# A change to a kernel

A Trainium2 kernel in raw Bass for eight cores. Each change is traced through the code before it is run; then its result is given, and at the end why.

## The inputs

From the reference program:

~~~python
kernel_name = 'mk_decoder_postln_d2_seqx_r8_44b737'
~~~

The reference program's inputs, by name, type and shape, before any split over the cores:

~~~text
x: float32 [32, 64, 256]
ctx_1024: float32 [32, 64, 128]
mask_BxS2_bf1: bool [32, 64]
L0_attn_Wq: float32 [256, 256]
L0_attn_Wk: float32 [16, 256]
L0_attn_Wv: float32 [16, 256]
L0_attn_Wo: float32 [256, 256]
L0_xattn_Wq: float32 [256, 2048]
L0_xattn_Wk: float32 [128, 2048]
L0_xattn_Wv: float32 [128, 2048]
L0_xattn_Wo: float32 [2048, 256]
L0_xattn_gq: float32 [128]
L0_xattn_gk: float32 [128]
L0_ffn_w_gate: int8 [256, 1024]
L0_ffn_w_up: int8 [256, 1024]
L0_ffn_w_down: int8 [1024, 256]
L0_ffn_s_gate: float32 [1024]
L0_ffn_s_up: float32 [1024]
L0_ffn_s_down: float32 [256]
L1_attn_Wq_c: float32 [256, 64]
L1_attn_Wq_up: float32 [64, 2048]
L1_attn_Wk: float32 [256, 128]
L1_attn_Wv: float32 [256, 128]
L1_attn_W_comp: float32 [4096, 128]
L1_attn_q_norm_w: float32 [128]
L1_attn_k_norm_w: float32 [128]
L1_attn_sink: float32 [16]
L1_attn_Wg: float32 [4, 512, 256]
L1_attn_Wo: float32 [1024, 256]
L1_xattn_Wq: float32 [256, 2048]
L1_xattn_Wk: float32 [128, 1024]
L1_xattn_Wv: float32 [128, 1024]
L1_xattn_Wo: float32 [2048, 256]
L1_ffn_wq_gate: int32 [704, 256]
L1_ffn_s_gate: float32 [704]
L1_ffn_wq_up: int32 [704, 256]
L1_ffn_s_up: float32 [704]
L1_ffn_wq_down: int32 [256, 704]
L1_ffn_s_down: float32 [256]
~~~

## The kernel

This version passes the check below. Parts that the changes do not touch are left out, as marked.

~~~python
from contextlib import ExitStack
import concourse.bass as bass
from concourse import mybir
F32 = mybir.dt.float32
BF16 = mybir.dt.bfloat16
F32R = mybir.dt.float32r
I32 = mybir.dt.int32
I8 = mybir.dt.int8
U8 = mybir.dt.uint8
ALU = mybir.AluOpType
ACT = mybir.ActivationFunctionType
AX = mybir.AxisListType
NCORES = 8
P = 128
B, T, D = 32, 64, 256
CB = B // NCORES
CN = CB * T
NT = CN // P
KD = D // P
H, HD = 16, 128
NP = H // 2
NU = H // 4
KV = 8
NB = 4
W1 = T + NB
NEG = -1e30
LN_EPS = 1e-5
FF0 = 1024 // P
# ... lines 29 to 35 stand in the diff
    turned0, valued0 = (lambda p: [("vt0", p)] if p < NP else []), (lambda p: [("v0", p, j) for j in both])
    early = [("k0", i) for i in range(8)] + turned0(0) + turned0(1)
    for p in range(NP - 1):
        early += valued0(p) + turned0(p + 2)
# ... lines 40 to 50 stand in the diff
    for n, name in enumerate(steps):
        b = KEY_BANK[name] if name in KEY_BANK else threes[name] if name in threes else (0, 1, 7)[n % 3] if n < len(early) else n % 2
        uses[b] = uses.get(b, 0) + 1
# ... lines 54 to 59 stand in the diff
    def count(self, ins):
        ins.then_inc(self.sem, 1)
        self.n += 1
        return self.n
    def then(self, ins):
        self.eng.wait_ge(self.sem, self.count(ins))
def build(nc, a, out):
    ctx = ExitStack()
    step_no = {name: n for name, (n, _, _) in STEP_AT.items()}
    with ctx:
        def sb(name, shape, dt=F32):
            return ctx.enter_context(nc.sbuf_tensor(name, shape, dt))
        def sem(name):
            return ctx.enter_context(nc.semaphore(name))
# ... lines 74 to 77 left out
        def view(region, at, *shape):
            n = 1
            for s in shape:
                n *= s
            v = region[:, at:at + n]
            if len(shape) == 2:
                v = v.rearrange("p (a b) -> p a b", b=shape[1])
            if len(shape) == 3:
                v = v.rearrange("p (a b c) -> p a b c", b=shape[1], c=shape[2])
            return v
# ... lines 88 to 95 left out
        first = sb("first", [P, 800])
        early = sb("early", [P, 456])
        late = sb("late", [P, 828])
        Y = sb("Y", [P, NT, D])
        VT = sb("VT", [P, 2, 2 * CN])
        Eflat = sb("E", [P, 2 * 8 * W1])
        PT = sb("PT", [P, 1024])
        OT = sb("OT", [P, 2048])
        HL, HLr = two_types("HL", 2048)
        small = sb("small", [P, 640])
        identb = sb("identb", [P, P], BF16)
# ... lines 107 to 112 stand in the diff
        sinkneg = sb("sinkneg", [P, H])
        sinkexp = sb("sinkexp", [P, H])
        sink8 = sb("sink8", [P, NU, 8])
        sinkexp8 = sb("sinkexp8", [P, NU, 8])
        rq = sb("rq", [P, NU, 8])
        kss, krs0 = sb("kss", [P, NT, H]), sb("krs0", [P, NT, H])
        mx, sm, rs = sb("mx", [P, 8]), sb("sm", [P, 8]), sb("rs", [P, 8])
        cb = sb("cb", [P, 2, 8, NB + 1])
        csum, cinv = sb("csum", [P, 8]), sb("cinv", [P, 8])
        bst = sb("bst", [P, NT, 6])
# ... lines 123 to 129 stand in the diff
        keep, blockmask, cols = view(late, 0, T), view(late, 64, NB), view(late, 68, 40)
        cos1, sin1, turn1 = view(late, 108, T), view(late, 172, T)[0:64], view(late, 236, T)
        sd0, sd1, sinkB = view(late, 300, D), view(late, 556, D), view(late, 812, H)
# ... lines 133 to 138 left out
        x1v_w, x1o_w, x1k_w, up_w = view(S1, 0, KV, HD), view(S1, 1024, H, D), view(S1, 5120, KV, HD), view(S1, 6144, NU, 4, P)
        f1_f32, f1_tail = view(S1, 0, 4096), view(S1, 4096, D)
# ... lines 141 to 144 left out
        kraw, qT = view(S5, 0, NT, H, HD), view(S5, 0, H, CN)
# ... lines 146 to 154 left out
        qcT, keysT, vals = view(S7, 0, CN), view(S7, 256, CB, W1), view(S7, 528, CB, HD)
        l1t1, l1t2, l1k = (view(S7, 1040 + CN * j, CN) for j in range(3))
        rotA, rotB = view(S7, 1808, 2, 2 * CN), view(S7, 2832, 2, 2 * CN)
        keysS = view(S7, 5136, CB, W1)
        x1q_hi = view(S7r, 1040, KD, H * HD)
        ckv, ckt, kwB = view(S7, 3856, HD)[0:16], view(S7, 3984, HD)[0:16], view(S7, 4112, HD)[0:16]
# ... lines 161 to 166 stand in the diff
        PT0, OT0 = view(PT, 0, 512), view(PT, 512, 2, P)
        PTx = PT[:].rearrange("p (s q t m) -> p s q t m", s=2, q=2, t=NT)
        PTl = PT[:].rearrange("p (q t l m) -> p q t l m", q=2, t=NT, l=2)
        E64 = Eflat[:, 0:2 * 8 * T].rearrange("p (r g k) -> p r g k", r=2, k=T)
        E = Eflat[:].rearrange("p (r g k) -> p r g k", r=2, k=W1)
# ... lines 172 to 174 left out
        f1_parts = ((f1g, f1_raw[0], slice(0, P), (slice(None), slice(0, FF1N))),
# ... lines 176 to 179 left out
        (d_x, d_first, d_early, d_a0, d_a0o, d_xv, d_xq, d_const, d_f0, d_l1, d_l1o, d_up, d_comp, d_x1, d_kw, d_x1q, d_f1, d_ck, d_out) = (
            sem("d_" + n) for n in ("x", "first", "early", "a0", "a0o", "xv", "xq", "const", "f0", "l1", "l1o", "up", "comp", "x1", "kw",
                                    "x1q", "f1", "ck", "out"))
        d_xk, d_xo = [sem(f"d_xk{i}") for i in range(2)], [sem(f"d_xo{i}") for i in range(2)]
        v_own, a_own, g_own = sem("v_own"), sem("a_own"), sem("g_own")
        const_v, const_g, const_a = sem("const_v"), sem("const_g"), sem("const_a")
        step_mm, step_free = sem("step_mm"), {b: sem(f"step_free{b}") for b in (0, 1, 4, 5, 7)}
        xt_psum, xt_ready = sem("xt_psum"), sem("xt_ready")
        y_done, y_read, ln_var, ln_log, ln_std, ln_done = (sem(n) for n in ("y_done", "y_read", "ln_var", "ln_log", "ln_std", "ln_done"))
        a0_w, a0_qmm, a0_kmm, a0_vmm, a0_q, a0_k, a0_vbd, a0_kbd = (
# ... lines 190 to 196 stand in the diff
        f_xhi, f_xlo, f_mm, f_silu, f_hid, f_hhi, f_hlo, f_down = (
            [sem(f"f{i}_{n}") for i in range(2)] for n in ("xhi", "xlo", "mm", "silu", "hid", "hhi", "hlo", "down"))
        (l_qcmm, l_qc, l_kmm, l_kcp, l_vmm, l_ckmm, l_cksum, l_ksq, l_ksum, l_kln, l_krs, l_keys, l_v, l_ckss, l_ckln, l_ckrs, l_ckv, l_ckT) = (
            sem("l_" + n) for n in ("qcmm", "qc", "kmm", "kcp", "vmm", "ckmm", "cksum", "ksq", "ksum", "kln", "krs", "keys", "v", "ckss", "ckln",
                                    "ckrs", "ckv", "ckT"))
        class Unit:
            s_done = s_free = z_ready = tanh = exp = cz = cexp = p_ready = t_done = pt_ready = v_done = ot_a = ot_v = o_done = None
        def unit(n, *more):
            U = Unit()
            U.s_done, U.s_free, U.exp, U.p_ready, U.t_done, U.pt_ready, U.o_done = (
                sem(f"{n}_{w}") for w in ("s_done", "s_free", "exp", "p_ready", "t_done", "pt_ready", "o_done"))
            return U, [sem(f"{n}_{w}") for w in more]
# ... lines 209 to 211 left out
        U4, _ = unit("xa1")
        def scale_bank(n):
            return (3, 7, 6)[n]
        def score_bank3(u):
            return 4 if u == 1 else 2
        def bank(i, n=512):
            return ps[:, i, 0:n]
        def step_bank(*step):
            return STEP_AT[step][1]
        def wait_copied(eng, *step):
            _, b, use = STEP_AT[step]
            eng.wait_ge(step_free[b], use)
# ... lines 224 to 226 left out
        def _(sp):
# ... lines 228 to 244 left out
            sp.wait_ge(step_mm, step_no["v0", NP - 1, 1] + 1)
# ... lines 246 to 249 left out
            sp.wait_ge(step_mm, step_no["q0", NP - 1] + 1)
            load(S2[:], a["x1_q"], d_x1q)
            sp.wait_ge(U1.s_done, NU)
# ... lines 253 to 255 left out
            sp.wait_ge(l_ckv, 1)
            for b in range(CB):
                sp.dma_start(vals[T:W1, b, :], ckv[NB * b:NB * b + NB, :]).then_inc(d_ck, 16)
            sp.wait_ge(step_mm, step_no["v1", NP - 1, 1] + 1)
# ... lines 260 to 268 left out
        def _(g):
            order = Order(g, g_own)
            g.memset(ones[:], 1.0).then_inc(const_g, 1)
# ... lines 272 to 277 stand in the diff
                g.tensor_tensor(kbd[:, b, :].rearrange("p (h k) -> p h k", k=T),
                                k0T[:, b * T:(b + 1) * T].unsqueeze(1).broadcast_to([P, 8, T]),
# ... lines 280 to 313 left out
        def _(pe):
            mm = pe.matmul
            issued = []
            def step(*name):
# ... lines 318 to 320 left out
                _, b, use = STEP_AT[name]
                if use >= 2:
                    pe.wait_ge(step_free[b], use - 1)
# ... lines 324 to 330 left out
            def cross_keys0(i):
# ... lines 332 to 337 left out
                mm(bank(b), ctxT[:, t * P:(t + 1) * P], xk_w[:, q * 512:(q + 1) * 512], start=True, stop=True).then_inc(step_mm, 1)
# ... lines 339 to 350 left out
            def values_out(vo, p, half, o_w, slot, shared):
                b = step(vo, p, half)
                wait_copied(pe, "vt" + vo[1], slot)
                for j in range(2):
                    for l in range(2):
                        s = 2 * half + j
                        x = VT[:, slot % 2, (p % 2 if shared else l) * CN + s * T:(p % 2 if shared else l) * CN + (s + 1) * T]
                        last = mm(ps[64 * l:64 * l + 64, b, j * D:(j + 1) * D], x, o_w[:, 2 * p + l, :], start=True, stop=True,
                                  skip_group_check=True)
                last.then_inc(step_mm, 1)
# ... lines 361 to 371 left out
            def turned1(gr):
                if gr == 0:
                    pe.wait_ge(d_x1, 16)
                values_turned("vt1", gr, x1v_w)
            def values1_pair(p):
                for half in range(2):
                    values_out("v1", p, half, x1o_w, p // 2, True)
# ... lines 379 to 383 left out
            def queries(name, i, w):
                b = step(name, i)
                for l in range(2):
                    h = 2 * i + l
                    for k in range(KD):
# ... lines 389 to 407 stand in the diff
                    mm(bank(b), identb[:], vmaskb[:].rearrange("p q t l k -> p (q t l k)"), start=True, stop=False, skip_group_check=True)
                for q in range(2):
# ... lines 410 to 428 left out
            def weigh_pairs(U, L, u):
                pe.wait_ge(U.pt_ready, u + 1)
                if u == 0:
                    pe.wait_ge(y_read, L + 1)
                for q in range(2):
                    for t in range(NT):
                        for j in range(2):
                            last = mm(ps[64 * j:64 * j + 64, 6, t * D:(t + 1) * D], PTx[:, u % 2, q, t, j * T:(j + 1) * T],
                                      VO[:, 2 * u + q, 2 * t + j, :], start=u == 0 and q == 0 and t == 0, stop=u == NU - 1 and q == 1,
                                      skip_group_check=True)
                last.then_inc(y_done if u == NU - 1 else U.o_done, 1)
# ... lines 440 to 466 left out
            for i in range(2):
                for k in range(KD):
                    last = mm(ps[:, 5, i * CN:(i + 1) * CN], a0q_w[:, k, i * P:(i + 1) * P], XT[:, k, :], start=k == 0, stop=k == 1,
                              skip_group_check=True)
# ... lines 471 to 508 left out
            wait_copied(pe, *max((n for n in STEPS[:STEPS.index(("q0", 0))] if step_bank(*n) == 7), key=STEPS.index))
# ... lines 510 to 513 left out
            def score1(u):
                for i in (2 * u, 2 * u + 1):
                    wait_copied(pe, "kt0", i)
                    wait_copied(pe, "q0", i)
# ... lines 518 to 520 left out
            for i in range(NP):
                queries("q0", i, xq_w)
# ... lines 523 to 529 stand in the diff
                    score1(1)
                    query_scales(0)
# ... lines 532 to 538 stand in the diff
                turn_pairs(U1, u)
                weigh_pairs(U1, 1, u - 1)
            weigh_pairs(U1, 1, NU - 1)
            turned1(0)
            turned1(1)
            values1_pair(0)
# ... lines 545 to 547 left out
            def ffn(i, weights):
# ... lines 549 to 554 left out
                for j in range(nj + 2):
# ... lines 556 to 566 left out
                    if j >= 2:
                        q, m = j - 2, sizes[j - 2]
                        pe.wait_ge(f_hhi[i], q + 1)
                        if q == 0:
                            pe.wait_ge(y_read, L + 1)
                        for n, (h, w) in enumerate(downs):
                            if h is h_lo:
                                pe.wait_ge(f_hlo[i], q + 1)
                            for t in range(NT):
                                last = mm(Yp[:, t, :], h[0:m, q % 2, t * P:(t + 1) * P], w[2][0:m, q, :],
                                          start=n == 0 and q == 0 and t == 0, stop=n == len(downs) - 1 and q == nj - 1,
                                          skip_group_check=True)
# ... lines 579 to 581 left out
            turned1(2)
            for p in (2, 3):
# ... lines 584 to 590 stand in the diff
                for j in range(2):
                    last = mm(ps[64 * j:64 * j + 64, 2, 0:CN], cq_w[:, k, :], XT[:, k, :], start=k == 0, stop=k == 1, skip_group_check=True)
            last.then_inc(l_qcmm, 1)
            for k in range(KD):
                last = mm(ps[:, 3, 0:CN], k1_w[:, k, :], XT[:, k, :], start=k == 0, stop=k == 1)
# ... lines 596 to 602 stand in the diff
                if u >= 2:
                    pe.wait_ge(U3.s_free, u)
# ... lines 605 to 614 left out
            def values3():
                for b in range(CB):
                    for k in range(KD):
                        last = mm(ps[0:64, 4, b * P:(b + 1) * P], XT[:, k, b * T:(b + 1) * T], v1_w[:, k, :], start=k == 0, stop=k == 1,
                                  skip_group_check=True)
                last.then_inc(l_vmm, 1)
                pe.wait_ge(l_ksq, 1)
                mm(ps[:, 2, 0:CN], ones[:], l1k, start=True, stop=True).then_inc(l_ksum, 1)
            def rope_pair(u):
                qr, qp = step("qr", u), step("qp", u)
                for a in range(2):
                    first = mm(ps[:, qr, a * CN:(a + 1) * CN], up_w[0:64, u, a, :], qcT[0:64, :], start=True, stop=True, skip_group_check=True)
                    second = mm(ps[:, qp, a * CN:(a + 1) * CN], up_w[64:P, u, a, :], qcT[64:P, :], start=True, stop=True, skip_group_check=True)
                first.then_inc(step_mm, 1)
                second.then_inc(step_mm, 1)
            def plain(u):
                qn = step("qn", u)
                for a in range(2):
                    last = mm(ps[:, qn, a * CN:(a + 1) * CN], up_w[0:64, u, 2 + a, :], qcT[0:64, :], start=True, stop=True, skip_group_check=True)
                last.then_inc(step_mm, 1)
# ... lines 635 to 664 stand in the diff
                    for h in range(4):
                        last = mm(ps[:, 7, half * CN:(half + 1) * CN], wg_w[:, 4 * u + h, half * P:(half + 1) * P], OTu[:, u % 2, :, h, :],
                                  start=h == 0, stop=h == 3, skip_group_check=True)
                last.then_inc(g_mm, 1)
            def project(u):
                pe.wait_ge(g_cp, u + 1)
                if u == 0:
                    pe.wait_ge(y_read, 4)
                for half in range(KD):
                    for t in range(NT):
# ... lines 675 to 684 stand in the diff
                    for t in range(NT):
# ... lines 686 to 698 stand in the diff
                        last = mm(o, vals[0:W1, 2 * t + j, :], PTl[0:W1, :, t, :, j * T:(j + 1) * T], start=True, stop=True,
                                  skip_group_check=True)
                last.then_inc(U3.v_done, 1)
                if u + 2 < NU:
# ... lines 703 to 752 left out
        def _(act):
            act_ = act.activation
            def step_copy(dst, step):
                n, b, _ = STEP_AT[step]
                act.wait_ge(step_mm, n + 1)
                act_(dst, bank(b), ACT.Copy).then_inc(step_free[b], 1)
            def xt_copy(n):
                act.wait_ge(xt_psum, n)
# ... lines 761 to 776 stand in the diff
                act_(e0[:, u % 2, :], e0[:, u % 2, :], ACT.Exp, scale=0.25).then_inc(U0.exp, 1)
            def raw_keys(i):
# ... lines 779 to 783 left out
            act_(q0T.rearrange("p a n -> p (a n)"), bank(5), ACT.Copy).then_inc(a0_q, 1)
# ... lines 785 to 790 left out
            for u in range(4):
# ... lines 792 to 794 left out
                act_(PT0, bank(3), ACT.Copy).then_inc(U0.pt_ready, 1)
                for p in (2 * u, 2 * u + 1):
                    if p < NP - 1:
                        values_copy("v0", p, 1)
                    if p + 2 < NP:
                        step_copy(VT[:, p % 2, :], ("vt0", p + 2))
                    if p == 2 * u and u + 2 < 4:
# ... lines 802 to 808 stand in the diff
                n, b, _ = STEP_AT["kt0", i]
                act.wait_ge(step_mm, n + 1)
                act_(kT0[:, 2 * i:2 * i + 2, :].rearrange("p h n -> p (h n)"), bank(b), ACT.Copy, scale=gqk_c).then_inc(step_free[b], 1)
# ... lines 812 to 814 left out
            ln_rstd(0)
            values_copy("v0", NP - 1, 1)
# ... lines 817 to 831 stand in the diff
                act_(E64[:, u % 2], E64[:, u % 2], ACT.Exp, scale=HD ** -0.5).then_inc(U.exp, 1)
            def turned_pairs(U, u):
                act.wait_ge(U.t_done, u + 1)
                if u >= 2:
                    act.wait_ge(U.o_done, u - 1)
                act_(PTx[:, u % 2].rearrange("p q t m -> p (q t m)"), bank(2 + u % 2), ACT.Copy).then_inc(U.pt_ready, 1)
# ... lines 838 to 850 stand in the diff
            for u in (2, 3):
                turned_pairs(U1, u)
            turned1(0)
            turned1(1)
# ... lines 855 to 858 left out
            def ffn(i, sg, xt_no, L):
# ... lines 860 to 864 left out
                act_(x_hi.rearrange("p k n -> p (k n)"), bank(7), ACT.Copy).then_inc(f_xhi[i], 1)
                for j in range(nj + 1):
                    if j < nj:
# ... lines 868 to 871 left out
                        act_(silu_b[0:m, j % 2, :], ps[0:m, 2 + j % 2, 0:CN], ACT.Silu, scale=sg[0:m, j:j + 1]).then_inc(f_silu[i], 1)
                    if j >= 1:
# ... lines 874 to 877 left out
                        act_(h_hi[0:m, (j - 1) % 2, :], silu_b[0:m, (j - 1) % 2, :], ACT.Copy).then_inc(f_hhi[i], 1)
                act.preload_act_table_set("natural_log_exp_and_others")
            ffn(0, sg0, 2, 2)
            turned1(2)
            ln_rstd(2)
            for step_ in (("v1", 2, 0), ("v1", 2, 1), ("v1", 3, 1)):
# ... lines 884 to 890 stand in the diff
                n, b, _ = STEP_AT["qn", u]
# ... lines 892 to 922 stand in the diff
                act_(sw, sw, ACT.Tanh, scale=1.0 / 50.0).then_inc(U3.tanh, 1)
                act.wait_ge(U3.tanh, u + 1)
                for q in range(2):
                    for l in range(2):
                        h = 4 * u + 2 * q + l
                        x = E[:, u % 2, 4 * q:4 * q + 4, 0:T].rearrange("p (t l) k -> p l t k", l=2)[:, l]
# ... lines 929 to 937 stand in the diff
                    act.wait_ge(U3.v_done, u)
                act_(PT[0:W1, :].rearrange("p (q m) -> p q m", q=2), ps[0:W1, 4:6, :], ACT.Copy).then_inc(U3.pt_ready, 1)
# ... lines 940 to 942 left out
                act_(OTu[:, u % 2, 1].rearrange("p h m -> p (h m)"), bank(1), ACT.Copy).then_inc(U3.ot_a, 1)
                if u + 2 < NU:
                    exp3(u + 2)
                if u == 0:
                    act.wait_ge(d_x1q, 16)
                    act.wait_ge(rope_done, NP)
                    act.wait_ge(d_ck, 16 * CB)
                cut = slice(512 * u, 512 * u + 512)
# ... lines 951 to 958 stand in the diff
                if k == 2:
                    ln_rstd(3)
            act.wait_ge(xt_psum, 4)
            act_(x_hi.rearrange("p k n -> p (k n)"), bank(7), ACT.Copy).then_inc(q1_xhi, 1)
            for i in range(NP):
                step_copy(qT[:, 2 * i:2 * i + 2, :].rearrange("p h n -> p (h n)"), ("q1", i))
# ... lines 965 to 968 left out
            def ffn1_high(u):
                if u == 0:
                    act.wait_ge(f1_int, 5)
                for w, src, p, at in f1_parts[u:u + 1]:
                    act_(w[0][(p,) + at], src, ACT.Copy).then_inc(f1_hi, 1)
# ... lines 974 to 983 left out
        def _(v):
            order = Order(v, v_own)
            tt, ts_, red = v.tensor_tensor, v.tensor_scalar, v.tensor_reduce
            def layer_norm(L, scale_row=None, beside=None):
                v.wait_ge(y_done, L + 1)
                if scale_row is None:
                    tt(Y[:], Yp, X[:], ALU.add).then_inc(y_read, 1)
                else:
                    tt(Y[:], Yp, scale_row.unsqueeze(1).broadcast_to([P, NT, D]), ALU.mult).then_inc(y_read, 1)
                v.wait_ge(y_read, L + 2)
# ... lines 994 to 1004 left out
                for t in range(NT):
                    ts_(X[:, t, :], Y[:, t, :], mv[:, t, 0:1], rstd[:, t:t + 1], ALU.subtract, ALU.mult).then_inc(ln_done, 1)
# ... lines 1007 to 1010 left out
                v.wait_ge(step_mm, step_no[step] + 1)
                return step_bank(*step)
# ... lines 1013 to 1022 stand in the diff
            v.wait_ge(a0_kmm, 1)
            v.tensor_copy(k0T, bank(2, CN)).then_inc(a0_k, 1)
            v.wait_ge(a0_vmm, 1)
            v.wait_ge(const_g, 2)
            for j in range(2):
                cp = v.tensor_copy(v0bd[64 * j:64 * j + 64, :, 16 * j:16 * j + 16],
# ... lines 1029 to 1031 left out
            cp.then_inc(a0_vbd, 1)
            def raw_keys(i):
                t, q = i % 2, i // 2
                b = step_wait(("k0", i))
                v.tensor_copy(kraw[:, t, 4 * q:4 * q + 4, :].rearrange("p h n -> p (h n)"), bank(b)).then_inc(step_free[b], 1)
            def key_sums(i):
                t, q = i % 2, i // 2
                v.wait_ge(k_sq, i + 1)
                red(kss[:, t, 4 * q:4 * q + 4], ksq[:, i, :].rearrange("p (h n) -> p h n", n=HD), AX.X, ALU.add).then_inc(k_red, 1)
# ... lines 1041 to 1055 left out
            def sinks():
                order.then(ts_(sinkneg[:], sinkB, 0.0, -1.0, ALU.max, ALU.mult))
                order.then(tt(sinkexp[:], sinkB, sinkneg[:], ALU.add))
                for t in range(NT):
                    pick_t = lambda x: x[:].rearrange("p u (q t l) -> p (u q) t l", q=2, t=NT)[:, :, t, :]
                    order.then(v.tensor_copy(pick_t(sink8), sinkB.rearrange("p (q l) -> p q l", l=2)))
                    cp = v.tensor_copy(pick_t(sinkexp8), sinkexp[:].rearrange("p (q l) -> p q l", l=2))
                    if t < NT - 1:
                        order.then(cp)
                cp.then_inc(const_v, 1)
# ... lines 1066 to 1083 left out
            for u in range(4):
# ... lines 1085 to 1098 left out
                v.tensor_copy(OT0[:, u % 2, :], bank(2, P)).then_inc(U0.ot_v, 1)
# ... lines 1100 to 1102 left out
            def turned_keys(i):
                b = step_wait(("kt0", i))
                v.tensor_scalar(kT0[:, 2 * i:2 * i + 2, :].rearrange("p h n -> p (h n)"), bank(b), gqk_c, None,
                                ALU.mult).then_inc(step_free[b], 1)
# ... lines 1107 to 1119 left out
            def softmax_scale(U, u):
                v.wait_ge(U.s_free, u + 1)
                tt(E64[:, u % 2], E64[:, u % 2], over(rq[:, u, :], T), ALU.mult).then_inc(U.z_ready, 1)
            def softmax_divide(U, u, masked=False):
# ... lines 1124 to 1126 left out
                order.then(v.reciprocal(rs[:], sm[:]))
                if masked:
                    by_tile = rs[:].rearrange("p (q t l) -> p q t l", q=2, t=NT)
                    order.then(tt(by_tile, by_tile, anykey[:].unsqueeze(1).unsqueeze(3).broadcast_to([P, 2, NT, 2]), ALU.mult))
                tt(e, e, over(rs[:], T), ALU.mult).then_inc(U.p_ready, 1)
            def query_scales(n):
# ... lines 1133 to 1140 stand in the diff
                v.wait_ge(r_rq, n + 1)
            for i in range(NP):
                b = step_wait(("q0", i))
                v.tensor_copy(qT[:, 2 * i:2 * i + 2, :].rearrange("p h n -> p (h n)"), bank(b)).then_inc(step_free[b], 1)
# ... lines 1145 to 1167 left out
            def ffn(i, su, xt_no):
# ... lines 1169 to 1173 left out
                for j in range(nj + 1):
# ... lines 1175 to 1179 left out
                    if j >= 1:
                        m = sizes[j - 1]
                        v.wait_ge(f_hhi[i], j)
                        tt(h_lo[0:m, (j - 1) % 2, :], silu_b[0:m, (j - 1) % 2, :], h_hi[0:m, (j - 1) % 2, :].bitcast(F32),
# ... lines 1184 to 1191 stand in the diff
            turnq = turn1.unsqueeze(1).broadcast_to([P, 2 * CB, T])
            r3 = lambda x: x.rearrange("p (b t) -> p b t", t=T)
# ... lines 1194 to 1196 left out
            order.then(tt(r3(l1t2[32:64, :]), r3(ps[0:32, 3, 0:CN]), sinb[0:32], ALU.mult))
            v.tensor_copy(l1t1[64:P, :], ps[64:P, 3, 0:CN]).then_inc(l_kcp, 1)
            order.then(tt(l1t1[0:64, :], l1t1[0:64, :], l1t2[0:64, :], ALU.add))
# ... lines 1200 to 1210 stand in the diff
                    tt(qT[rows, h:h + 2, :].rearrange("p h n -> p (h n)"), rotA[rows, u % 2, :], rotB[rows, u % 2, :],
                       ALU.add).then_inc(rope_done, 1)
            v.wait_ge(l_ckmm, 1)
            order.then(v.tensor_copy(ckt, ps[0:16, 5, 0:HD]))
# ... lines 1215 to 1224 left out
            v.scalar_tensor_tensor(out=ckv, in0=ckt, scalar=cks[:, 2:3], in1=kwB, op0=ALU.mult, op1=ALU.mult).then_inc(l_ckv, 1)
            rotate(1)
            v.wait_ge(l_krs, 1)
# ... lines 1228 to 1239 stand in the diff
            def out_copy3(u):
                v.wait_ge(U3.v_done, u + 1)
                if u >= 2:
                    v.wait_ge(U3.o_done, u - 1)
                v.tensor_copy(OTu[:, u % 2, 0].rearrange("p h m -> p (h m)"), bank(0)).then_inc(U3.ot_v, 1)
            def front3(u):
# ... lines 1246 to 1249 left out
                tt(e.rearrange("p (q g) k -> p q g k", q=2), ps[:, score_bank3(u):score_bank3(u) + 2, 0:4 * W1].rearrange("p q (g k) -> p q g k", k=W1),
                   rq[:, u, :].rearrange("p (q g) -> p q g", q=2).unsqueeze(3).broadcast_to([P, 2, 4, W1]), ALU.mult).then_inc(U3.s_free, 1)
# ... lines 1252 to 1276 left out
            def group_copy(u):
                v.wait_ge(g_mm, u + 1)
                if u >= 2:
                    v.wait_ge(U3.o_done, u - 1)
                v.tensor_copy(VT[:, u % 2, :], bank(7)).then_inc(g_cp, 1)
# ... lines 1282 to 1290 stand in the diff
                    group_copy(u - 1)
                if u + 1 < NU:
                    back3(u + 1)
                out_copy3(u)
                if u + 2 < NU:
# ... lines 1296 to 1300 left out
            tt(x_lo.rearrange("p k n -> p (k n)"), bank(7), x_hi.rearrange("p k n -> p (k n)").bitcast(F32), ALU.subtract).then_inc(q1_xlo, 1)
# ... lines 1302 to 1311 left out
def tables():
# ... lines 1313 to 1316 left out
    key = np.arange(T)
# ... lines 1318 to 1320 left out
    part = np.arange(D) % 16
# ... lines 1322 to 1336 left out
def layouts(i):
    import numpy as np
    g = {k: np.asarray(v) for k, v in i.items()}
    straight = np.array([0, 2, 4, 6, 1, 3, 5, 7, 8, 10, 12, 14, 9, 11, 13, 15])
    partner = np.array([1, 3, 5, 7, 0, 2, 4, 6, 9, 11, 13, 15, 8, 10, 12, 14])
    heads = 16 * np.arange(H)[:, None]
    qT, kT = g["L0_attn_Wq"].T, g["L0_attn_Wk"].T
# ... lines 1344 to 1363 left out
    plain = np.stack([np.concatenate([up4[:, :, 1, a][..., 64:], up4[:, :, 0, a][..., 64:]], 2) for a in range(2)], 2)
# ... lines 1365 to 1404 left out
~~~

## The check

Each version is built for the chip and then run in the instruction-level simulator with its race detector on. The run must end, and the outputs must be finite and agree with the reference within bounds. A version can fail by a data race, a semaphore race, a deadlock, NaN or inf, wrong values, a read of memory that it has not written, or a refusal by the build. The simulator fills memory that was never written with NaN and refuses most reads of bytes that still belong to an earlier tile.

## Change 1, to the kernel above

~~~diff
--- before.py
+++ after.py
@@ -29,7 +29,6 @@
 FF1_SIZES = [128] * 5 + [64]
 FF1N = 704
 FF1P = 6 * P
-BESIDE = {1: ("v1", 5, 0), 2: ("v1", 5, 1)}
 KEY_BANK = {("kt0", 2): 4, ("kt0", 3): 5, ("kt0", 6): 4, ("kt0", 7): 5}
 def step_order():
     both = (0, 1)
@@ -40,11 +39,8 @@
     early += [("kt0", 0), ("kt0", 1)] + valued0(NP - 1)
     turned1, valued1 = (lambda g: [("vt1", g)]), (lambda g: [("v1", p, j) for p in (2 * g, 2 * g + 1) for j in both])
     late = [("kt0", i) for i in range(2, 8)] + [("q0", i) for i in range(NP)]
-    late += turned1(0) + turned1(1) + valued1(0) + turned1(2) + valued1(1) + turned1(3) + valued1(2)[0:2]
-    rope = []
-    for u in range(NU):
-        rope += [("qr", u), ("qp", u), ("qn", u)] + ([BESIDE[u]] if u in BESIDE else [])
-    rope += valued1(3)
+    late += turned1(0) + turned1(1) + valued1(0) + turned1(2) + valued1(1) + turned1(3)
+    rope = [(name, u) for u in range(NU) for name in ("qr", "qp", "qn")] + valued1(2) + valued1(3)
     rest = [("k1", i) for i in range(4)] + [("q1", i) for i in range(NP)]
     steps, uses, at = early + late + rope + rest, {}, {}
     threes = {name: (0, 1, 7)[n % 3] for n, name in enumerate(rope)}
@@ -54,6 +50,7 @@
         at[name] = (n, b, uses[b])
     return steps, at
 STEPS, STEP_AT = step_order()
+LAST_V1 = {b: max((n for n in STEPS if n[0] == "v1" and STEP_AT[n][1] == b), key=STEPS.index) for b in (0, 1, 7)}
 class Order:
     def __init__(self, eng, sem):
         self.eng, self.sem, self.n = eng, sem, 0
@@ -107,6 +104,7 @@
         causalb = sb("causalb", [P, 8, T], BF16)
         ones = sb("ones", [P, P])
         pick = sb("pick", [P, 64])
+        picks = sb("picks", [P, 2, 36])
         vmask8 = sb("vmask8", [P, NT, T], U8)
         vmaskb = sb("vmaskb", [P, 2, NT, 2, T], BF16)
         anykey = sb("anykey", [P, NT])
@@ -123,7 +121,8 @@
         mv = sb("mv", [P, NT, 2])
         std, rstd = sb("std", [P, NT]), sb("rstd", [P, NT])
         cks = sb("cks", [16, 4])
-        eps5, eps6, eps6b, minus128 = (sb(n, [P, 1]) for n in ("eps5", "eps6", "eps6b", "minus128"))
+        eps = sb("eps", [P, 4])
+        eps5, eps6, eps6b, minus128 = (eps[:, i:i + 1] for i in range(4))
         ps = ctx.enter_context(nc.psum_tensor("ps", [P, 8, 512], F32))
         XT, a0k_w, a0v_w = view(first, 0, KD, CN), view(first, 512, KD, P), view(first, 768, KD, 16)
         ident, causal, headmask, ctxT = view(early, 0, P), view(early, P, T), view(early, 192, 8), view(early, 200, CN)
@@ -161,6 +160,7 @@
         cq_w, k1_w, v1_w = view(small, 0, KD, 64), view(small, 128, KD, HD), view(small, 384, KD, HD)
         raw0 = view(HL, 0, 1536).bitcast(I32)
         SQ = view(OT, 0, 2, 4, CN)
+        SQ1 = OT[:].rearrange("p (s i a m) -> p s i a m", s=2, i=2, a=2)
         silu_b = view(OT, 0, 2, CN)
         OTu = OT[:].rearrange("p (s t h m) -> p s t h m", s=2, t=NT, h=4)
         rrow = view(VT[:].rearrange("p a b -> p (a b)"), 0, CN)
@@ -190,7 +190,7 @@
             sem("a0_" + n) for n in ("w", "qmm", "kmm", "vmm", "q", "k", "vbd", "kbd"))
         k_sq, k_red, k_ln, k_rs, k_norm = (sem("k_" + n) for n in ("sq", "red", "ln", "rs", "norm"))
         q_sq, q_sum, r_ln, r_row, r_T, r_rq = (sem(n) for n in ("q_sq", "q_sum", "r_ln", "r_row", "r_T", "r_rq"))
-        rope_done = sem("rope_done")
+        rope_done, plain_done, rot_read = sem("rope_done"), sem("plain_done"), sem("rot_read")
         f0_cvt, f1_cvt, f1_hi, f1_int = (sem(n) for n in ("f0_cvt", "f1_cvt", "f1_hi", "f1_int"))
         q1_whi, q1_wlo, q1_xhi, q1_xlo = (sem("q1_" + n) for n in ("whi", "wlo", "xhi", "xlo"))
         g_mm, g_cp = sem("g_mm"), sem("g_cp")
@@ -272,6 +272,11 @@
             g.memset(v0bd, 0.0).then_inc(const_g, 1)
             order.then(g.memset(pick[:], 0.0))
             g.memset(pick[:, 32:33], 1.0).then_inc(const_g, 1)
+            order.then(g.memset(picks[:], 0.0))
+            for i, rows in ((0, slice(0, 64)), (1, slice(64, P))):
+                g.memset(picks[rows, i, 3:4], 1.0).then_inc(const_g, 1)
+                g.memset(picks[rows, 1 - i, 19:20], 1.0).then_inc(const_g, 1)
+            g.wait_ge(const_g, 7)
             g.wait_ge(d_early, 16)
             g.wait_ge(a0_k, 1)
             for b in range(CB):
@@ -389,19 +394,29 @@
                         last = mm(ps[:, b, l * CN:(l + 1) * CN], w[:, k, h * HD:(h + 1) * HD], XT[:, k, :], start=k == 0, stop=k == 1,
                                   skip_group_check=True)
                 last.then_inc(step_mm, 1)
-            def square_sums(n, u):
-                first, last_, b = ((0, 1, scale_bank(0)), (2, 3, scale_bank(1)))[u // 2] if n == 0 else (0, NU - 1, scale_bank(2))
-                pe.wait_ge(q_sq, NP * n + 2 * u + 2)
-                if n == 1 and u == 0:
-                    pe.wait_ge(y_read, 4)
+            def square_sums(u):
+                first, last_, b = ((0, 1, scale_bank(0)), (2, 3, scale_bank(1)))[u // 2]
+                pe.wait_ge(q_sq, 2 * u + 2)
                 for g in range(4):
                     last = mm(ps[32 * g:32 * g + 32, b, 0:CN], pick[:, 32 - u:64 - u], SQ[:, u % 2, g, :], start=u == first, stop=u == last_,
                               skip_group_check=True)
                 last.then_inc(q_sum, 1)
+            def turned_sums(u):
+                wait_copied(pe, "qr", u)
+                wait_copied(pe, "qn", u)
+                if u == 0:
+                    pe.wait_ge(const_g, 7)
+                    pe.wait_ge(y_read, 4)
+                for i in range(2):
+                    for a in range(2):
+                        last = mm(ps[32 * a:32 * a + 32, scale_bank(2), 0:CN], picks[:, i, 3 - u:35 - u], SQ1[:, u % 2, i, a, :],
+                                  start=u == 0 and i == 0, stop=u == NU - 1 and i == 1, skip_group_check=True)
+                last.then_inc(q_sum, 1)
             def query_scales(n):
+                m = (P, P, 64)[n]
                 pe.wait_ge(r_row, n + 1)
                 for t in range(NT):
-                    last = pe.transpose(ps[:, scale_bank(n), t * P:(t + 1) * P], rrow[:, t * P:(t + 1) * P], ident)
+                    last = pe.transpose(ps[:, scale_bank(n), t * P:t * P + m], rrow[0:m, t * P:(t + 1) * P], ident[0:m, 0:m])
                 last.then_inc(r_T, 1)
             def score(U, u, b, w, keys, masked=False):
                 if masked:
@@ -523,7 +538,7 @@
                 if i == 1:
                     pe.wait_ge(const_g, 3)
                 if i >= 2 and i % 2 == 0:
-                    square_sums(0, i // 2 - 1)
+                    square_sums(i // 2 - 1)
                 if i == 3:
                     score1(0)
                 if i == 4:
@@ -532,7 +547,7 @@
                 if i == 6:
                     score1(2)
             turn_pairs(U1, 0)
-            square_sums(0, NU - 1)
+            square_sums(NU - 1)
             score1(3)
             query_scales(1)
             for u in range(1, NU):
@@ -584,7 +599,6 @@
                 values1_pair(p)
             transposes(3)
             turned1(3)
-            values1_pair(4)
             pe.wait_ge(xt_ready, 2)
             pe.wait_ge(d_l1, 16)
             for k in range(KD):
@@ -596,7 +610,7 @@
             last.then_inc(l_kmm, 1)
             def score3(u):
                 pe.wait_ge(rope_done, 2 * u + 2)
-                wait_copied(pe, "qn", u)
+                pe.wait_ge(plain_done, 2 * u + 2)
                 if u == 0:
                     pe.wait_ge(l_keys, 4)
                     pe.wait_ge(l_v, 1)
@@ -635,30 +649,29 @@
             compressed()
             pe.wait_ge(l_qc, 1)
             pe.wait_ge(d_up, 16)
-            for u in range(NU):
+            rope_pair(0)
+            plain(0)
+            values3()
+            rope_pair(1)
+            plain(1)
+            pe.wait_ge(l_ckv, 1)
+            pe.wait_ge(l_kcp, 1)
+            pe.transpose(ps[:, 3, 0:16], ckv, ident[0:16, 0:16]).then_inc(l_ckT, 1)
+            turned_sums(0)
+            for u in range(2, NU):
                 rope_pair(u)
                 plain(u)
-                if u in BESIDE:
-                    _, p, half = BESIDE[u]
-                    values_out("v1", p, half, x1o_w, p // 2, True)
-                if u == 0:
-                    values3()
-                if u == 1:
-                    pe.wait_ge(l_ckv, 1)
-                    pe.wait_ge(l_kcp, 1)
-                    pe.transpose(ps[:, 3, 0:16], ckv, ident[0:16, 0:16]).then_inc(l_ckT, 1)
-                if u >= 1:
-                    square_sums(1, u - 1)
+                turned_sums(u - 1)
             score3(0)
+            turned_sums(NU - 1)
             score3(1)
-            square_sums(1, NU - 1)
             def group_product(u):
                 pe.wait_ge(U3.ot_v, u + 1)
                 pe.wait_ge(U3.ot_a, u + 1)
                 if u == 0:
                     pe.wait_ge(d_l1o, 16)
                     pe.wait_ge(r_rq, 3)
-                    wait_copied(pe, "v1", NP - 1, 1)
+                    wait_copied(pe, *LAST_V1[7])
                 else:
                     pe.wait_ge(g_cp, u)
                 for half in range(KD):
@@ -675,10 +688,11 @@
                         last = mm(Yp[:, t, :], VT[:, u % 2, half * CN + t * P:half * CN + (t + 1) * P], wo_w[:, KD * u + half, :],
                                   start=u == 0 and half == 0 and t == 0, stop=u == NU - 1 and half == KD - 1, skip_group_check=True)
                 last.then_inc(y_done if u == NU - 1 else U3.o_done, 1)
-            values_out("v1", NP - 2, 0, x1o_w, (NP - 2) // 2, True)
+            values_out("v1", 4, 0, x1o_w, 2, True)
             query_scales(2)
-            values_out("v1", NP - 2, 1, x1o_w, (NP - 2) // 2, True)
-            values1_pair(NP - 1)
+            values_out("v1", 4, 1, x1o_w, 2, True)
+            values1_pair(5)
+            values1_pair(6)
             for u in range(NU):
                 pe.wait_ge(U3.p_ready, u + 1)
                 for q in range(2):
@@ -686,13 +700,15 @@
                         for l in range(2):
                             last = pe.transpose(ps[0:W1, 4 + q, (t * 2 + l) * P:(t * 2 + l + 1) * P], E[:, u % 2, (q * NT + t) * 2 + l, :], ident)
                 last.then_inc(U3.t_done, 1)
+                if u == 0:
+                    values1_pair(7)
                 if u >= 1:
                     group_product(u - 1)
                 pe.wait_ge(U3.pt_ready, u + 1)
                 if u == 0:
                     pe.wait_ge(d_ck, 16 * CB)
-                    wait_copied(pe, "v1", NP - 2, 1)
-                    wait_copied(pe, "v1", NP - 1, 0)
+                    for b in range(2):
+                        wait_copied(pe, *LAST_V1[b])
                 for t in range(NT):
                     for j in range(2):
                         o = bank(t).rearrange("p (q l m) -> p q l m", q=2, l=2)[:, :, :, j * T:(j + 1) * T]
@@ -761,16 +777,17 @@
                 act_(XT.rearrange("p k n -> p (k n)"), bank(7), ACT.Copy).then_inc(xt_ready, 1)
             def ln_rstd(L):
                 act.wait_ge(ln_var, L + 1)
-                act_(std[:], mv[:, :, 1], ACT.Ln, bias=eps5[:, 0:1]).then_inc(ln_log, 1)
+                act_(std[:], mv[:, :, 1], ACT.Ln, bias=eps5).then_inc(ln_log, 1)
                 act.wait_ge(ln_log, L + 1)
                 act_(rstd[:], std[:], ACT.Exp, scale=-0.5).then_inc(ln_std, 1)
             def values_copy(vo, p, half):
                 step_copy(VO[:, p, 2 * half:2 * half + 2, :].rearrange("p b n -> p (b n)"), (vo, p, half))
             def q_scales(n, scale, bias):
+                m = (P, P, 64)[n]
                 act.wait_ge(q_sum, (NU // 2, NU, 2 * NU)[n])
-                act_(rrow, ps[:, scale_bank(n), 0:CN], ACT.Ln, scale=scale, bias=bias).then_inc(r_ln, 1)
+                act_(rrow[0:m], ps[0:m, scale_bank(n), 0:CN], ACT.Ln, scale=scale, bias=bias[0:m]).then_inc(r_ln, 1)
                 act.wait_ge(r_ln, n + 1)
-                act_(rrow, rrow, ACT.Exp, scale=-0.5).then_inc(r_row, 1)
+                act_(rrow[0:m], rrow[0:m], ACT.Exp, scale=-0.5).then_inc(r_row, 1)
             act.preload_act_table_set("natural_log_exp_and_others")
             def exp0(u):
                 act.wait_ge(U0.s_free, u + 1)
@@ -802,7 +819,7 @@
                         exp0(u + 2)
                 if u == 1:
                     act.wait_ge(k_red, 8)
-                    act_(kss[:], kss[:], ACT.Ln, scale=1.0 / HD, bias=eps5[:, 0:1]).then_inc(k_ln, 1)
+                    act_(kss[:], kss[:], ACT.Ln, scale=1.0 / HD, bias=eps5).then_inc(k_ln, 1)
                     act.wait_ge(k_ln, 1)
                     act_(krs0[:], kss[:], ACT.Exp, scale=-0.5).then_inc(k_rs, 1)
             def turned_keys(i):
@@ -817,15 +834,11 @@
             turned_keys(2)
             turned_keys(4)
             xt_copy(1)
-            def squares(n, i):
+            def squares(i):
                 u, half = divmod(i, 2)
-                if n == 0:
-                    wait_copied(act, "q0", i)
-                else:
-                    act.wait_ge(rope_done, i + 1)
-                    wait_copied(act, "qn", u)
+                wait_copied(act, "q0", i)
                 if u >= 2:
-                    act.wait_ge(q_sum, NU * n + u - 1)
+                    act.wait_ge(q_sum, u - 1)
                 act_(SQ[:, u % 2, 2 * half:2 * half + 2, :], qT[:, 2 * i:2 * i + 2, :], ACT.Square).then_inc(q_sq, 1)
             def exp_pairs(U, u):
                 act.wait_ge(U.z_ready if U is U1 else U.s_free, u + 1)
@@ -838,13 +851,13 @@
             def turned1(gr):
                 step_copy(VT[:, gr % 2, :], ("vt1", gr))
             for i in range(NP):
-                squares(0, i)
+                squares(i)
                 if i == 4:
-                    q_scales(0, 1.0 / HD, eps5[:, 0:1])
+                    q_scales(0, 1.0 / HD, eps5)
                 if i in (5, 6):
                     exp_pairs(U1, i - 5)
             turned_pairs(U1, 0)
-            q_scales(1, 1.0 / HD, eps5[:, 0:1])
+            q_scales(1, 1.0 / HD, eps5)
             exp_pairs(U1, 2)
             turned_pairs(U1, 1)
             exp_pairs(U1, 3)
@@ -884,7 +897,6 @@
                 values_copy(*step_)
             xt_copy(3)
             turned1(3)
-            values_copy("v1", 4, 1)
             act.wait_ge(l_qcmm, 1)
             act_(qcT, ps[:, 2, 0:CN], ACT.Copy).then_inc(l_qc, 1)
             def plain_copy(u):
@@ -892,31 +904,34 @@
                 act.wait_ge(step_mm, n + 1)
                 for q, rows in ((0, slice(64, P)), (1, slice(0, 64))):
                     h = 4 * u + 2 * q
-                    cp = act_(qT[rows, h:h + 2, :].rearrange("p h n -> p (h n)"), ps[rows, b, :], ACT.Copy)
-                cp.then_inc(step_free[b], 1)
+                    act_(qT[rows, h:h + 2, :].rearrange("p h n -> p (h n)"), ps[rows, b, :], ACT.Copy).then_inc(plain_done, 1)
+                if u >= 2:
+                    act.wait_ge(q_sum, NU + u - 1)
+                act_(SQ1[:, u % 2, 1].rearrange("p a m -> p (a m)"), bank(b), ACT.Square).then_inc(step_free[b], 1)
+            def turned_squares(u):
+                _, b, _ = STEP_AT["qr", u]
+                act.wait_ge(rot_read, u + 1)
+                act_(SQ1[:, u % 2, 0].rearrange("p a m -> p (a m)"), bank(b), ACT.Square).then_inc(step_free[b], 1)
             act.wait_ge(l_kcp, 1)
             act_(l1k, ps[:, 3, 0:CN], ACT.Square).then_inc(l_ksq, 1)
             plain_copy(0)
             act.wait_ge(l_cksum, 1)
             act_(ckv, ckt, ACT.Square, accum_out=cks[:, 0:1]).then_inc(l_ckss, 1)
             act.wait_ge(l_ckss, 1)
-            act_(cks[:, 1:2], cks[:, 0:1], ACT.Ln, scale=1.0 / HD, bias=eps6[0:16, 0:1]).then_inc(l_ckln, 1)
+            act_(cks[:, 1:2], cks[:, 0:1], ACT.Ln, scale=1.0 / HD, bias=eps6[0:16]).then_inc(l_ckln, 1)
             act.wait_ge(l_ckln, 1)
             act_(cks[:, 2:3], cks[:, 1:2], ACT.Exp, scale=-0.5).then_inc(l_ckrs, 1)
             act.wait_ge(const_v, 3)
             act_(sinkexp8[:], sinkexp8[:], ACT.Exp).then_inc(const_a, 1)
             act.wait_ge(l_ksum, 1)
-            act_(l1k, ps[:, 2, 0:CN], ACT.Ln, scale=1.0 / HD, bias=eps6[:, 0:1]).then_inc(l_kln, 1)
+            act_(l1k, ps[:, 2, 0:CN], ACT.Ln, scale=1.0 / HD, bias=eps6).then_inc(l_kln, 1)
             act.wait_ge(l_kln, 1)
             act_(l1k, l1k, ACT.Exp, scale=-0.5).then_inc(l_krs, 1)
             for u in range(NU):
-                if u + 1 < NU:
-                    plain_copy(u + 1)
-                for i in (2 * u, 2 * u + 1):
-                    squares(1, i)
-                if u + 1 in BESIDE:
-                    values_copy(*BESIDE[u + 1])
-            q_scales(2, 1.0, eps6b[:, 0:1])
+                if u >= 1:
+                    plain_copy(u)
+                turned_squares(u)
+            q_scales(2, 1.0, eps6b)
             def exp3(u):
                 act.wait_ge(U3.s_free, u + 1)
                 sw = E[:, u % 2, :, 0:T]
@@ -929,9 +944,12 @@
                         act_(x, x, ACT.Exp, scale=50.0, bias=sinkneg[:, h:h + 1]).then_inc(U3.exp, 1)
                 act.wait_ge(U3.cz, u + 1)
                 act_(cb[:, u % 2], cb[:, u % 2], ACT.Exp).then_inc(U3.cexp, 1)
-            for u in range(2):
-                exp3(u)
-                values_copy("v1", 6 + u, 1)
+            exp3(0)
+            values_copy("v1", 4, 1)
+            values_copy("v1", 5, 1)
+            exp3(1)
+            values_copy("v1", 6, 1)
+            values_copy("v1", 7, 1)
             for u in range(NU):
                 act.wait_ge(U3.t_done, u + 1)
                 if u >= 1:
@@ -951,8 +969,8 @@
                 act_(x1q_hi[:, :, cut], x1q_w[:, :, cut], ACT.Copy).then_inc(q1_whi, 1)
                 act.wait_ge(d_f1, 32)
                 part = f1_f32[:, 1024 * u:1024 * u + 1024]
-                act_(part, part.bitcast(I32), ACT.Identity, bias=minus128[:, 0:1]).then_inc(f1_int, 1)
-            act_(f1_tail[0:64], f1_tail[0:64].bitcast(I32), ACT.Identity, bias=minus128[0:64, 0:1]).then_inc(f1_int, 1)
+                act_(part, part.bitcast(I32), ACT.Identity, bias=minus128).then_inc(f1_int, 1)
+            act_(f1_tail[0:64], f1_tail[0:64].bitcast(I32), ACT.Identity, bias=minus128[0:64]).then_inc(f1_int, 1)
             act.preload_act_table_set("natural_log_exp_and_others")
             for k in range(4):
                 step_copy(kT1[:, 2 * k:2 * k + 2, :].rearrange("p h n -> p (h n)"), ("k1", k))
@@ -1013,10 +1031,10 @@
             def values_copy(vo, p, half):
                 b = step_wait((vo, p, half))
                 v.tensor_copy(VO[:, p, 2 * half:2 * half + 2, :].rearrange("p b n -> p (b n)"), bank(b)).then_inc(step_free[b], 1)
-            v.memset(minus128[:], -128.0)
-            v.memset(eps5[:], 1e-5).then_inc(y_read, 1)
-            v.memset(eps6[:], 1e-6)
-            v.memset(eps6b[:], 1e-6 * HD)
+            v.memset(minus128, -128.0)
+            v.memset(eps5, 1e-5).then_inc(y_read, 1)
+            v.memset(eps6, 1e-6)
+            v.memset(eps6b, 1e-6 * HD)
             v.wait_ge(d_early, 16)
             order.then(v.tensor_copy(identb[:], ident))
             v.tensor_copy(causalb[:], causal.unsqueeze(1).broadcast_to([P, 8, T])).then_inc(const_v, 1)
@@ -1133,8 +1151,11 @@
                 units = (slice(0, NU // 2), slice(NU // 2, NU), slice(0, NU))[n]
                 v.wait_ge(r_T, n + 1)
                 for t in range(NT):
-                    cp = v.tensor_copy(rq[:].rearrange("p u (q t l) -> p u q t l", q=2, t=NT)[:, units, :, t, :],
-                                       ps[:, scale_bank(n), t * P:(t + 1) * P].rearrange("p (q l r) -> p r q l", q=2, l=2)[:, units])
+                    if n < 2:
+                        row = ps[:, scale_bank(n), t * P:(t + 1) * P].rearrange("p (q l r) -> p r q l", q=2, l=2)
+                    else:
+                        row = ps[:, scale_bank(n), t * P:t * P + 64].rearrange("p (l q r) -> p r q l", q=2, l=2)
+                    cp = v.tensor_copy(rq[:].rearrange("p u (q t l) -> p u q t l", q=2, t=NT)[:, units, :, t, :], row[:, units])
                     if t == 0:
                         order.then(cp)
                 cp.then_inc(r_rq, 1)
@@ -1184,8 +1205,7 @@
                            ALU.subtract).then_inc(f_hlo[i], 1)
             ffn(0, su0, 2)
             layer_norm(2, sd0)
-            for p in range(3, 5):
-                values_copy("v1", p, 0)
+            values_copy("v1", 3, 0)
             cosb = cos1[0:64].unsqueeze(1).broadcast_to([64, CB, T])
             sinb = sin1.unsqueeze(1).broadcast_to([64, CB, T])
             cosq = cos1.unsqueeze(1).broadcast_to([P, 2 * CB, T])
@@ -1200,11 +1220,11 @@
             def rotate(u):
                 b = step_wait(("qr", u))
                 straight = tt(r3(rotA[:, u % 2, :]), r3(bank(b)), cosq, ALU.mult)
-                straight.then_inc(step_free[b], 1)
+                straight.then_inc(rot_read, 1)
                 b = step_wait(("qp", u))
                 crossed = tt(r3(rotB[:, u % 2, :]), r3(bank(b)), turnq, ALU.mult)
                 crossed.then_inc(step_free[b], 1)
-                wait_copied(v, "qr", u)
+                v.wait_ge(rot_read, u + 1)
                 wait_copied(v, "qp", u)
                 for q, rows in ((0, slice(0, 64)), (1, slice(64, P))):
                     h = 4 * u + 2 * q
@@ -1228,12 +1248,12 @@
             v.wait_ge(l_kcp, 1)
             v.scalar_tensor_tensor(out=keysT[:, :, 0:T], in0=r3(l1t1), scalar=qkw_c, in1=r3(l1k), op0=ALU.mult,
                                    op1=ALU.mult).then_inc(l_keys, 1)
-            rotate(2)
             v.wait_ge(l_ckT, 1)
             ts_(keysT[:, :, T:W1], ps[:, 3, 0:16].rearrange("p (b n) -> p b n", n=NB), qw_c, None, ALU.mult).then_inc(l_keys, 1)
             v.wait_ge(l_keys, 2)
             for lower, upper in ((slice(0, 64), slice(64, P)), (slice(64, P), slice(0, 64))):
                 v.tensor_copy(keysS[lower], keysT[upper]).then_inc(l_keys, 1)
+            rotate(2)
             rotate(3)
             query_scales(2)
             v.wait_ge(const_a, 1)
@@ -1282,9 +1302,11 @@
             front3(0)
             compressed3(0)
             front3(1)
-            values_copy("v1", 6, 0)
+            values_copy("v1", 4, 0)
+            values_copy("v1", 5, 0)
             back3(0)
             compressed3(1)
+            values_copy("v1", 6, 0)
             values_copy("v1", 7, 0)
             for u in range(NU):
                 if u >= 1:
~~~

### Trace

1. The diff, hunk by hunk.
   - Step order: `BESIDE` goes. ("v1",4,*) leaves `late`. `rope` becomes the twelve qr/qp/qn names, then v1 of pairs 4 to 7. `LAST_V1` is new.
   - New tiles: `picks` [P,2,36], and `eps` [P,4], which replaces four [P,1] tiles. `SQ1` is a view of `OT`.
   - Semaphores: `plain_done` and `rot_read` are new; `const_g` gains four increments.
   - PE: `turned_sums` replaces `square_sums(1, u)` in bank 6. `query_scales(2)` transposes 64 rows. `score3` waits on `plain_done`. `values1_pair(4)` leaves its place after `turned1(3)`. The rope loop is partly unrolled, and v1 4 to 7 are issued after `turned_sums(3)`.
   - ACT: squares are taken from the PSUM banks of qr and qn. `q_scales(2)` writes 64 rows of `rrow`. The v1 copies move.
   - VectorE: `rotate` increments `rot_read`. `query_scales(2)` reads rows as (l q r). `rotate(2)` and the v1 copies move.

2. Step names and banks. `rope` index n gives bank (0,1,7)[n%3], so qr is in 0, qp in 1 and qn in 7. Then v1: (4,0)→0, (4,1)→1, (5,0)→7, (5,1)→0, (6,0)→1, (6,1)→7, (7,0)→0, (7,1)→1. PE issues them in this order. `LAST_V1` is (7,0) for bank 0, (7,1) for bank 1 and (6,1) for bank 7. (6,1) is issued before `group_product(0)`, and (7,*) before the bank 0 and 1 waits. `late` loses two names and `rope` gains two, so k1 and q1 keep their parity.

3. Are `picks` the right selectors? For u=0 the slice is 3:35, for u=3 it is 0:32, inside 36. The one at column 3 lands at output row u, the one at 19 at 16+u. For q=0, rows 0:64 of qr (i=0) and rows 64:P of qn (i=1) go to row 32a+u. That matches `plain_copy`, which puts rows 64:P into heads 4u and 4u+1. For q=1 the other halves go to 32a+16+u. The read `"p (l q r) -> p r q l"` on 64 columns has r=16, so row 32l+16q+u is found. Rotation keeps the sum of squares of each pair, given plain cosines and signed sines; the table lines are left out.

4. Are `picks` written before use? `order.then` finishes the zero fill. Four memsets then raise `const_g` from 3 to 7, and PE waits for 7 at u=0.

5. `SQ1` slots. It spans 2·2·2·256 = 2048 floats, all of `OT`. `plain_copy(2)` waits for `q_sum` NU+1 = 5. The first layer gives 4 and `turned_sums(0)` the fifth, so slot 0 is read by then. `turned_squares(2)` comes later on ACT. For u=3 the wait is 6, after `turned_sums(1)`.

6. Bank 0 with two readers. VectorE reads qr and raises `rot_read`; ACT waits `rot_read` u+1, squares, and only then raises `step_free[0]`. The reads are ordered and PE cannot overwrite early. The qn bank is read by ACT alone, and its last Square frees it. `turned_sums(u)` waits for both releases, which are also the completions of the two squares.

7. Can the rope part deadlock? PE's `rope_pair(1)` needs `turned_squares(0)`, which on ACT follows `l_ksum`. `values3()` raises that before `rope_pair(1)`. `turned_squares(1)` needs `rotate(1)` on VectorE, which needs only qr and qp of u=1. `plain_copy(2)` needs `turned_sums(0)`, issued before `rope_pair(2)`. No cycle shows here.

8. Moved reads of `VT`. What does v1 of pair 4 read, and who writes it? `values1_pair(p)` passes slot p//2 with `shared` True, and the operand is `VT[:, slot % 2, (p % 2) * CN + s * T : ...]`. For p=4 the slot is 2, so it reads `VT[:, 0, 0:256]`, 64 columns per s. Pair 5 reads `VT[:, 0, 256:512]`, pairs 6 and 7 read `VT[:, 1, :]`. The data of pairs 4 and 5 come from ACT's `turned1(2)`.

9. The other tenant of these bytes: `rrow = view(VT[:].rearrange("p a b -> p (a b)"), 0, CN)` is flat columns 0 to 255, exactly `VT[:, 0, 0:256]`. `q_scales(2)` writes `rrow[0:64]` with the Ln and again with the Exp. Its only waits are `q_sum` 2·NU = 8 and its own `r_ln`. Before the change `values1_pair(4)` ran ahead of all the rope work, and the late pairs 5, 6 and 7 lay outside `rrow`.

10. Does anything now order them? PE runs `turned_sums(3)`, which raises `q_sum` to 8, then `score3(1)`, then `values_out("v1", 4, 0, x1o_w, 2, True)`. That call waits for the vt1 copy of slot 2 and for bank 0 released by qr of u=3. Neither involves the `rrow` write. ACT, once `q_sum` is 8, waits for nothing from PE's v1 step. So ACT's write of partitions 0 to 63 and PE's read of partitions 0 to 127 of the same columns are unordered. The Trainium skill states that the engines run in parallel and meet only through semaphores.

11. The second half is ordered, in the wrong direction. `query_scales(2)` makes PE wait for `r_row` 3, and `values_out("v1", 4, 1, ...)` follows. It reads `VT[0:64, 0, 128:256]` after both writes, so it multiplies reciprocal norms as if they were values of head pair 4. Those numbers would be finite and wrong, but they surface in an output much later than the race.

12. Remaining places. `rrow[64:]` is not read, because the transpose takes `rrow[0:m]` with `ident[0:m, 0:m]`. `score3` has its plain rows from `plain_done` 2u+2. The `eps` slices are [P,1], and the sub-slices [0:16] and [0:64] match their outputs.

13. Weighing. The steps, selectors, slots and waits of the new square sums hold. Moving pair 4 behind `q_scales(2)` leaves its stationary operand in the bytes of `rrow`. The first meeting is PE's read for ("v1",4,0) against ACT's Ln write, with no semaphore between them on any schedule. The race detector should name it before the wrong values can be compared.

Verdict before the run: it fails with a data race (chance of passing: 3 in 100).

### Result

The version failed with a data race.

~~~text
RaceCondition: Single-core race (core 0)
READ(VT) without proper synchronization with prior op WRITE(VT) which is Activation instruction #114, but this READ is only synchronized with Activation instructions through #113.
Prior Instruction I-1905 : ACT Activation wait:S[q_sum]>=8 out=[dt.float32@VT_set:[[1024, 64], [1, 256]]] in=[dt.float32@ps_set+3072:[[4096, 64], [1, 256]], dt.float32@eps_set+2:[[4, 64], [1, 1]], 1, 0] func=ActivationFunctionType.Ln  update:S[r_ln]++1
Current Instruction I-1030 :  PE Matmult wait:S[step_free0]>=21 out=[dt.float32@ps_set:[[4096, 64], [1, 256]]] in=[dt.float32@S1_set+3072:[[8192, 128], [1, 256]], dt.float32@VT_set:[[1024, 128], [1, 64]]] start_tensor_calc=True stop_tensor_calc=True tile_size=(128, 64) tile_position=(0, 0) 
~~~

## Trying a fix

Steps 9 to 11 found this. Activation's Ln I-1905, behind only `q_sum` >= 8, writes `rrow` in `VT`; PE's I-1030 is ("v1",4,0), behind `step_free0` >= 21. The repair must finish both pair 4 reads before Ln; `rrow` elsewhere needs space the printed lines cannot vouch for.

~~~diff
--- before.py
+++ after.py
@@ -665,4 +665,5 @@
             score3(0)
             turned_sums(NU - 1)
+            values1_pair(4)
             score3(1)
             def group_product(u):
@@ -689,7 +690,5 @@
                                   start=u == 0 and half == 0 and t == 0, stop=u == NU - 1 and half == KD - 1, skip_group_check=True)
                 last.then_inc(y_done if u == NU - 1 else U3.o_done, 1)
-            values_out("v1", 4, 0, x1o_w, 2, True)
             query_scales(2)
-            values_out("v1", 4, 1, x1o_w, 2, True)
             values1_pair(5)
             values1_pair(6)
@@ -932,4 +931,5 @@
                     plain_copy(u)
                 turned_squares(u)
+            act.wait_ge(step_mm, step_no["v1", 4, 1] + 1)
             q_scales(2, 1.0, eps6b)
             def exp3(u):
~~~

Both pair 4 products now precede the awaited `step_mm` count, so Ln follows their reads. Step order is kept. Bank 0 is released by `turned_squares(3)`, ahead of the new wait on Activation, and bank 1 by `rotate(3)`, which needs nothing behind that wait, so no cycle is expected. Pairs 5 to 7 lie outside `rrow`. The remaining risk is a second fault in the moved copies or in left-out lines that this race hid. Chance of passing: 84 in 100.

The patched version passed the check.

The passing run confirms that the patch, the earlier place of pair 4 together with the new `step_mm` wait, removes the race and brings no deadlock in the simulator; the patched version was not run on a chip. It cures the fault. It gives up pair 4's place around `query_scales(2)`: both halves run before `score3(1)`, and the Ln waits for them. The forecast on `rotate(3)` rests partly on left-out VectorE lines. No hunk was tested alone.

## Why change 1 failed

The rule is that when one engine reuses bytes which another engine reads for an earlier tenant, semaphores, directly or through a chain, must order the write after those reads. Before the change, `values1_pair(4)` preceded the rope work on PE, so its reads came before the `q_sum` that releases the Ln. A chip is exposed to the same race: the Trainium skill's overview calls unsynced concurrent access to the same memory a real hazard.

The trace in hindsight. The forecast before the run of change 1 was right. Steps 8 to 10 decided it: the `VT` columns, the `rrow` overlap and the missing wait, all borne out by the message. Step 7 is false in "needs only qr and qp of u=1": on VectorE's queue `rotate(1)` stands behind `v.wait_ge(l_ckmm, 1)` and the ckv product, and the `rot_read` increment itself needs qr but not qp. Its question about deadlock, and the questions of selectors and slots in steps 3 and 5, are settled for the simulator by the patched version, which keeps those lines. Step 3 rested on left-out tables, as it said. The wrong values of step 11, a second effect of the same move, were not run; the patched version lacks them, since both halves of pair 4 are read before `q_scales(2)` writes `rrow`.

To carry over. When a matmul is moved later on its queue, list every view that shares its operand's bytes and check that a semaphore orders each such write against the read in its new place.
